# A change to a kernel

A Trainium2 kernel in Tile for eight cores. Each change is traced through the code before it is run; then its result is given, and at the end why.

## The inputs

From the reference program:

~~~python
kernel_name = 'mk_audio_tower_d1_tok_audfeat768_r4_e9f6dd'
~~~

The reference program's inputs, by name, type and shape, before any split over the cores:

~~~text
x: bfloat16 [8, 1024, 192]
L0_tok_w: bfloat16 [192, 1]
L0_tok_b: bfloat16 [1]
L0_attn_Wq: bfloat16 [4, 192, 192]
L0_attn_bq: bfloat16 [4, 192]
L0_attn_Wk: bfloat16 [4, 192, 192]
L0_attn_bk: bfloat16 [4, 192]
L0_attn_Wv: bfloat16 [4, 192, 192]
L0_attn_bv: bfloat16 [4, 192]
L0_attn_Wc: bfloat16 [4, 192, 192]
L0_attn_bc: bfloat16 [4, 192]
L0_attn_Wo: bfloat16 [4, 192, 192]
L0_attn_bo: bfloat16 [4, 192]
L0_attn_g1: bfloat16 [4, 192]
L0_attn_b1: bfloat16 [4, 192]
L0_attn_Wi: bfloat16 [4, 192, 768]
L0_attn_bi: bfloat16 [4, 768]
L0_attn_Wo2: bfloat16 [4, 768, 192]
L0_attn_bo2: bfloat16 [4, 192]
L0_attn_g2: bfloat16 [4, 192]
L0_attn_b2: bfloat16 [4, 192]
L0_ffn_enc_w: bfloat16 [192, 64]
L0_ffn_enc_b: bfloat16 [64]
L0_ffn_sw_w: bfloat16 [64, 8]
L0_ffn_sw_b: bfloat16 [8]
L0_ffn_w1: bfloat16 [8, 192, 64]
L0_ffn_b1: bfloat16 [8, 64]
L0_ffn_w2: bfloat16 [8, 64, 192]
L0_ffn_b2: bfloat16 [8, 192]
~~~

## The kernel

This version passes the check below. Lines that stand in the diff are not repeated here, as marked.

~~~python
import math
from concourse import bass, mybir
import concourse.tile as tile
F32 = mybir.dt.float32
BF = mybir.dt.bfloat16
HF = mybir.dt.float16
I32 = mybir.dt.int32
AF = mybir.ActivationFunctionType
ALU = mybir.AluOpType
AX = mybir.AxisListType
L, H, D, DH, F = 4, 12, 192, 16, 768
NTOK, S = 1024, 717
NB = 6
HW = (384, 333)
QS = 384
ROWS = (128, 128, 128, 128, 128, 77)
BETA_STANDIN = 0.6
HP = 6
def input_shard_spec():
    return {"x": (("core_a", "core_b", "hbm"), None, None)}
class K:
    def __init__(self, tc, ins, outs):
        self.tc, self.nc, self.ins, self.outs = tc, tc.nc, ins, outs
    def mm(self, out, lhsT, rhs, start, stop):
        self.nc.tensor.matmul(out, lhsT=lhsT, rhs=rhs, start=start, stop=stop)
    def tr_(self, out, in_, ident):
        self.nc.tensor.transpose(out, in_, ident)
    def st(self, shape, dt, name):
        return self.cp.tile(shape, dt, name=name)
    def t_bank(self):
        return self.pp.tile([128, 512], F32, tag="t", bufs=2, name="t_ps")
    def s_bank(self):
        return self.pp.tile([128, 2, 512], F32, tag="s", bufs=2, name="s_ps")
    def tr_bank(self, dt):
        return self.pp.tile([128, 1024], dt, tag="tr", bufs=1, name="tr_ps")
    def dma(self, out, in_):
        self.ndma = getattr(self, "ndma", 0) + 1
        (self.nc.sync, self.nc.gpsimd)[self.ndma % 2].dma_start(out=out, in_=in_)
# ... lines 39 to 60 stand in the diff
        nc, ins = self.nc, self.ins
        st = self.st
        self.x_sb = self.sp.tile([128, 8, D], BF, name="x_sb")
        xv = ins["x"][0].rearrange("(p j) d -> p j d", j=8)
        nc.sync.dma_start(out=self.x_sb[:, 0:4], in_=xv[:, 0:4])
        self.w_b = self.sp.tile([128, D], BF, name="w_b")
        nc.scalar.dma_start(out=self.w_b[:], in_=ins["L0_tok_w"][:, 0].partition_broadcast(128))
        nc.scalar.dma_start(out=self.x_sb[:, 4:8], in_=xv[:, 4:8])
        self.tokb = st([128, 1], BF, "tokb")
        nc.gpsimd.dma_start(out=self.tokb[:], in_=ins["L0_tok_b"][:].partition_broadcast(128))
        self.idf = st([128, 128], F32, "idf")
        nc.gpsimd.memset(self.idf[:], 0.0)
        nc.gpsimd.affine_select(out=self.idf[:], in_=self.idf[:], pattern=[[-1, 128]], compare_op=ALU.not_equal,
                                fill=1.0, base=0, channel_multiplier=1)
        self.idh = st([128, 128], HF, "idh")
        self.idb = st([128, 128], BF, "idb")
        self.dI = st([128, 128], HF, "dI")
        self.m2 = self.sp.tile([128, 8, 128], BF, name="m2")
        nc.gpsimd.memset(self.m2[:], 0.5)
        nc.gpsimd.affine_select(out=self.m2[:], in_=self.m2[:], pattern=[[0, 8], [-1, 128]], compare_op=ALU.is_gt,
                                fill=-0.5, base=0, channel_multiplier=1)
        self.m8 = st([128, 8, 8], F32, "m8")
        nc.gpsimd.memset(self.m8[:], 1.0)
        nc.gpsimd.affine_select(out=self.m8[:], in_=self.m8[:], pattern=[[1, 8], [-1, 8]], compare_op=ALU.is_gt,
                                fill=0.0, base=0, channel_multiplier=0)
        self.iota = self.sp.tile([128, 768], HF, name="iota")
        nc.gpsimd.iota(self.iota[:], pattern=[[1, 768]], base=0, channel_multiplier=0, allow_small_or_imprecise_dtypes=True)
        self.mhalf = st([128, 3], F32, "mhalf")
        nc.gpsimd.memset(self.mhalf[:], -0.5)
        self.iota8 = st([128, 3, 8], F32, "iota8")
        nc.gpsimd.iota(self.iota8[:], pattern=[[0, 3], [1, 8]], base=0, channel_multiplier=0, allow_small_or_imprecise_dtypes=True)
# ... lines 92 to 143 stand in the diff
        self.cn = [st([128, 3, H, 32], BF, "cn")] * 2
        for h in range(1):
            z.memset(self.qn[h][:, :, :, 16:], 0.0)
            z.memset(self.kn[h][:, :, :, 16:], 0.0)
            z.memset(self.kn[h][:, :, :, 16:17], 1.0)
            z.memset(self.cn[h][:, :, :, 16:], 0.0)
        self.onesb = st([128, 128], BF, "onesb")
        z.memset(self.onesb[:], 1.0)
        self.Kms = [st([128, H], F32, f"Kms{p}") for p in range(2)]
        self.recs = st([128, L, 2, HP, 12], F32, "recs")
        self.h_nat = st([128, NB, D], BF, "h_nat")
        self.out_nat = st([128, NB, D], BF, "out_nat")
    def e_tiles(self):
        st = lambda sh, dt, nm: self.ep.tile(sh, dt, name=nm)
# ... lines 158 to 176 stand in the diff
        nc.vector.tensor_copy(self.idb[:], self.idf[:])
        nc.vector.tensor_scalar(self.dI[:], self.idf[:], 1.0 - math.exp(-1.0), None, op0=ALU.mult)
        self.sel = self.st([8, 512], BF, "sel")
        nc.gpsimd.memset(self.sel[:], 1.0)
        nc.gpsimd.affine_select(out=self.sel[:], in_=self.sel[:], pattern=[[1, 512]], compare_op=ALU.is_ge,
                                fill=0.0, base=0, channel_multiplier=-64)
        nc.gpsimd.affine_select(out=self.sel[:], in_=self.sel[:], pattern=[[-1, 512]], compare_op=ALU.is_ge,
# ... lines 184 to 194 stand in the diff
        s = wp.tile([128, 8], F32, name="s", bufs=1)
        for j0 in (0, 4):
            nc.vector.tensor_tensor(prod[:, j0:j0 + 4], self.x_sb[:, j0:j0 + 4],
                                    self.w_b[:].unsqueeze(1).broadcast_to([128, 4, D]), op=ALU.mult)
            nc.vector.tensor_reduce(s[:, j0:j0 + 4], prod[:, j0:j0 + 4], axis=AX.X, op=ALU.add)
        nc.vector.tensor_scalar(s[:], s[:], self.tokb[:], None, op0=ALU.add)
        ns = wp.tile([128, 8], F32, name="ns", bufs=1)
        nc.vector.tensor_scalar(ns[:], s[:], -1.0, None, op0=ALU.mult)
        sB = wp.tile([128, 8, 128], F32, name="sB", bufs=1)
        nc.vector.tensor_copy(sB[:], s[:].unsqueeze(2).broadcast_to([128, 8, 128]))
        srow = self.s_bank()
        sr = srow[:].rearrange("p a b -> p (a b)")
        for j in range(8):
            self.tr_(sr[:, j * 128:(j + 1) * 128], sB[:, j], self.idf[:])
        SS = wp.tile([128, 8], F32, name="SS", bufs=1)
        TC = wp.tile([128, 8], F32, name="TC", bufs=1)
        for j in range(8):
            jk = wp.tile([128, 1024], BF, name="jk", bufs=2)
            nc.scalar.activation(jk[:], sr, AF.Sign, bias=ns[:, j:j + 1], accum_out=SS[:, j:j + 1])
            jk2 = wp.tile([128, 1024], BF, name="jk2", bufs=2)
            nc.vector.scalar_tensor_tensor(jk2[:], sr, s[:, j:j + 1], self.m2[:].rearrange("p a b -> p (a b)"),
                                           op0=ALU.is_equal, op1=ALU.mult, accum_out=TC[:, j:j + 1])
        eq = wp.tile([128, 8, 8], F32, name="eq", bufs=1)
        nc.vector.tensor_tensor(eq[:], s[:].unsqueeze(2).broadcast_to([128, 8, 8]),
                                s[:].unsqueeze(1).broadcast_to([128, 8, 8]), op=ALU.is_equal)
        nc.vector.tensor_tensor(eq[:], eq[:], self.m8[:], op=ALU.mult)
        cr = wp.tile([128, 8], F32, name="cr", bufs=1)
        nc.vector.tensor_reduce(cr[:], eq[:], axis=AX.X, op=ALU.add)
        nc.vector.tensor_tensor(TC[:], TC[:], cr[:], op=ALU.add)
        rank = wp.tile([128, 8], F32, name="rank", bufs=1)
        nc.vector.tensor_scalar(SS[:], SS[:], 0.5, 512.0, op0=ALU.mult, op1=ALU.add)
        nc.vector.tensor_tensor(rank[:], SS[:], TC[:], op=ALU.add)
        oh = wp.tile([128, 8, 768], BF, name="oh", bufs=1)
        for j in range(8):
            nc.vector.tensor_scalar(oh[:, j], self.iota[:], rank[:, j:j + 1], None, op0=ALU.is_equal)
        for half in range(2):
            ys = [self.t_bank(), self.t_bank()]
            for lb in range(3):
                y = ys[lb // 2][:, (lb % 2) * D:(lb % 2 + 1) * D]
                b = half * 3 + lb
                for j in range(8):
                    self.mm(y, oh[:, j, b * 128:(b + 1) * 128], self.x_sb[:, j], j == 0, j == 7)
            hn = self.h_nat[:, half * 3:half * 3 + 3]
            nc.vector.tensor_copy(hn[:, 0:2], ys[0][:, 0:2 * D].rearrange("p (a d) -> p a d", a=2))
            nc.vector.tensor_copy(hn[:, 2], ys[1][:, 0:D])
            yv = [hn[:, 0], hn[:, 1], hn[:, 2]]
            self.ln_T(yv, half, 1e-5, None, self.xT[half])
    def ln_T(self, ys, half, eps, gb, dst):
        nc, wp = self.nc, self.wp
        n = HW[half]
        st6 = wp.tile([128, 3, 6], F32, name="st6", bufs=2)
        mv = wp.tile([128, 3, 2], F32, name="mv", bufs=2)
        for lb in range(3):
            nc.vector.bn_stats(st6[:, lb], ys[lb])
        for lb in range(3):
            nc.vector.bn_aggr(mv[:, lb], st6[:, lb])
        rstd = wp.tile([128, 3], F32, name="rstd", bufs=2)
        nc.gpsimd.tensor_scalar(rstd[:], mv[:, :, 1], eps, None, op0=ALU.add)
        nc.gpsimd.tensor_tensor(rstd[:], rstd[:], self.mhalf[:], op=ALU.pow)
        z = wp.tile([128, 3, D], HF, name="z16", bufs=2)
        for lb in range(3):
            nc.vector.tensor_scalar(z[:, lb], ys[lb], mv[:, lb, 0:1], rstd[:, lb:lb + 1],
                                    op0=ALU.subtract, op1=ALU.mult)
        self.toT(z, half, gb, dst)
    def toT(self, z, half, gb, dst):
        nc = self.nc
        n = HW[half]
        tr = self.tr_bank(HF)
# ... lines 263 to 279 stand in the diff
        p = l % 2
        n = HW[half]
        xA, xB = self.xT[half]
        qn, kn, cn, V = self.qn[half], self.kn[half], self.cn[half], self.V[p][half]
        craw = wp.tile([128, 3, D], BF, name="craw", bufs=1)
        hd = lambda a: a.rearrange("p (h d) -> p h d", d=DH)
        for lb in range(3):
            cs = slice(lb * 128, lb * 128 + 128)
            t1 = self.t_bank()
            self.mm(t1[:, 0:384], xA[:, cs], self.lw[l]["WA"][:, 0:2].rearrange("p m n -> p (m n)"), True, False)
            self.mm(t1[:, 0:384], xB[:, cs], self.lw[l]["WB"][:, 0:2].rearrange("p m n -> p (m n)"), False, True)
            nc.vector.tensor_copy(craw[:, lb], t1[:, 0:D])
            nc.vector.tensor_copy(kn[:, lb, :, 0:DH], hd(t1[:, D:2 * D]))
            t2 = self.t_bank()
            self.mm(t2[:, 0:384], xA[:, cs], self.lw[l]["WA"][:, 2:4].rearrange("p m n -> p (m n)"), True, False)
# ... lines 295 to 300 stand in the diff
        if half == 0:
            sqk = wp.tile([128, 3, H, DH], BF, name="sqk", bufs=1)
            nc.gpsimd.tensor_tensor(sqk[:], kn[:, :, :, 0:DH], kn[:, :, :, 0:DH], op=ALU.mult)
            t = self.t_bank()
            for lb in range(3):
                self.mm(t[:, 0:D], self.onesb[:], sqk[:, lb].rearrange("p h d -> p (h d)"), lb == 0, lb == 2)
            nc.vector.tensor_reduce(self.Kms[p][:], hd(t[:, 0:D]), axis=AX.X, op=ALU.add)
        nc.gpsimd.tensor_tensor(sqc[:], craw[:], craw[:], op=ALU.mult)
        nc.vector.tensor_reduce(nrm[:, 0], sqc[:].rearrange("p b (h d) -> p b h d", d=DH), axis=AX.X, op=ALU.add)
        nc.gpsimd.tensor_tensor(sqq[:], qn[:, :, :, 0:DH], qn[:, :, :, 0:DH], op=ALU.mult)
        nc.vector.tensor_reduce(nrm[:, 1], sqq[:], axis=AX.X, op=ALU.add)
        nc.vector.tensor_tensor(nrm[:, 1], nrm[:, 1], self.Kms[p][:].unsqueeze(1).broadcast_to([128, 3, H]), op=ALU.mult)
        nf = nrm[:].rearrange("p a b h -> p (a b h)")
        y = wp.tile([128, 72], F32, name="nwt", bufs=2)
        xh = wp.tile([128, 72], F32, name="xh", bufs=2)
        tt = wp.tile([128, 72], F32, name="tt", bufs=2)
        nc.vector.tensor_scalar(y[:].bitcast(I32), nf.bitcast(I32), -0.5, 1597463007.0, op0=ALU.mult, op1=ALU.add)
        nc.vector.tensor_scalar(xh[:], nf, -0.5, None, op0=ALU.mult)
        for _ in range(2):
            nc.vector.tensor_tensor(tt[:], y[:], y[:], op=ALU.mult)
            nc.vector.tensor_tensor(tt[:], tt[:], xh[:], op=ALU.mult)
            nc.vector.scalar_tensor_tensor(y[:], tt[:], 1.5, y[:], op0=ALU.add, op1=ALU.mult)
        nc.vector.tensor_tensor(cn[:, :, :, 0:DH], craw[:].rearrange("p b (h d) -> p b h d", d=DH),
                                y[:, 0:36].rearrange("p (b h) -> p b h", h=H).unsqueeze(3).broadcast_to([128, 3, H, DH]),
# ... lines 325 to 330 stand in the diff
                for lb in range(3):
# ... lines 332 to 339 stand in the diff
                for lb in range(3):
                    nr = ROWS[half * 3 + lb]
                    self.tr_(tr[:, gi * QS + lb * 128:gi * QS + lb * 128 + nr],
                             cn[0:nr, lb, 4 * g:4 * g + 4].rearrange("p h d -> p (h d)"), self.idb[0:nr, 0:nr])
# ... lines 344 to 403 stand in the diff
        av = acc[:, 0:204].rearrange("p (h l m d) -> p h l m d", h=2, l=3, m=2)
        i2 = hp % 2
        for hh in range(2):
            h = 2 * hp + hh
            for lb in range(3):
                cs = slice(lb * 128, lb * 128 + 128)
                for m in range(2):
                    ops = []
                    for r in range(NB):
                        kh, rl = r // 3, r % 3
                        kr = ROWS[r]
                        if m == 1:
                            e = ((self.E2AA[hp], self.E2AB[i2]), (self.E2BA[i2], self.E2BB[i2]))[kh][qh][0:kr, rl, hh, cs]
# ... lines 417 to 431 stand in the diff
                    for i, (a, b) in enumerate(ops):
                        self.mm(av[:, hh, lb, m], a, b, i == 0, i == len(ops) - 1)
        af = acc[:, 0:204].rearrange("p (c d) -> p c d", d=17)
        rec = self.recs[:, l, qh, hp]
        nc.vector.reciprocal(rec, af[:, :, 16])
        cm = self.wp.tile([128, 2, 3, 2, DH], F32, name="cm", bufs=2)
        nc.vector.tensor_tensor(cm[:].rearrange("p h l m d -> p (h l m) d"), af[:, :, 0:DH],
                                rec.unsqueeze(2).broadcast_to([128, 12, DH]), op=ALU.mult)
        o = self.ctx[qh][:, :, 2 * hp * DH:(2 * hp + 2) * DH].rearrange("p l (h d) -> p h l d", h=2)
        nc.vector.tensor_tensor(o, cm[:, :, :, 0], cm[:, :, :, 1], op=ALU.add)
    def tail(self, l, half):
        nc, wp = self.nc, self.wp
# ... lines 444 to 449 stand in the diff
        ys = [ts[lb // 2][:, (lb % 2) * D:(lb % 2 + 1) * D] for lb in range(3)]
        for lb in range(3):
            cs = slice(lb * 128, lb * 128 + 128)
            self.mm(ys[lb], xB[:, cs], self.lw[l]["RBo"][:], True, False)
# ... lines 454 to 466 stand in the diff
            cs = slice(lb * 128, lb * 128 + 128)
            self.mm(ys[lb], aB[:, cs], self.lw[l]["RBo2"][:], True, False)
# ... lines 469 to 475 stand in the diff
        xA, xB = self.xT[half]
        tA, tB = self.aT[half]
        ts = [self.t_bank(), self.t_bank()]
        ys = [ts[lb // 2][:, (lb % 2) * D:(lb % 2 + 1) * D] for lb in range(3)]
        for lb in range(3):
# ... lines 481 to 498 stand in the diff
        lg = wp.tile([128, 3, 8], F32, name="lg", bufs=2)
        nc.vector.tensor_copy(lg[:].rearrange("p a e -> p (a e)"), t[:, 0:24])
        mx = wp.tile([128, 3], F32, name="mx", bufs=2)
        nc.vector.tensor_reduce(mx[:], lg[:], axis=AX.X, op=ALU.max)
        df = wp.tile([128, 3, 8], F32, name="df", bufs=2)
# ... lines 504 to 509 stand in the diff
        nc.vector.reciprocal(sm[:], sm[:])
        ix = wp.tile([128, 3, 8], F32, name="ix", bufs=2)
        nc.vector.tensor_scalar(ix[:], df[:], 0.0, 100.0, op0=ALU.is_lt, op1=ALU.mult)
        nc.vector.tensor_tensor(ix[:], ix[:], self.iota8[:], op=ALU.add)
        mi = wp.tile([128, 3], F32, name="mi", bufs=2)
        nc.vector.tensor_reduce(mi[:], ix[:], axis=AX.X, op=ALU.min)
        nc.vector.tensor_tensor(ix[:], ix[:], mi[:].unsqueeze(2).broadcast_to([128, 3, 8]), op=ALU.is_equal)
        gt = wp.tile([128, 3, 8], HF, name="gt", bufs=2)
        nc.vector.tensor_tensor(gt[:], ix[:], sm[:].unsqueeze(2).broadcast_to([128, 3, 8]), op=ALU.mult)
# ... lines 519 to 533 stand in the diff
            nc.vector.tensor_tensor(hg[:, c, 0:n], h1[:, 0:n], t[:, 0:n], op=ALU.mult)
        ts = [self.t_bank(), self.t_bank()]
        ys = [ts[lb // 2][:, (lb % 2) * D:(lb % 2 + 1) * D] for lb in range(3)]
        for lb in range(3):
            cs = slice(lb * 128, lb * 128 + 128)
# ... lines 539 to 544 stand in the diff
        nc.vector.tensor_tensor(on[:, 2], ts[1][:, 0:D], h2[:, 2], op=ALU.add)
    def run(self):
        tc = self.tc
        with tc.sbuf_pool(name="const", bufs=1) as self.cp, tc.sbuf_pool(name="lw", bufs=2) as self.lp, \
                tc.sbuf_pool(name="work", bufs=2) as self.wp, tc.psum_pool(name="psum", bufs=1) as self.pp:
            with tc.sbuf_pool(name="sel", bufs=1) as self.sp:
                self.load()
                self.consts2()
# ... lines 553 to 594 stand in the diff
        every = gp.__enter__().tile([128, 8, NB * D], BF, name="every")
        mine = self.out_nat
        with tc.collective(replica_groups=[list(range(8))], shared_outs=[every[:]], sems=1) as cc:
            (recv,) = cc.sems
            cc.remote_dma_broadcast_einops(every[:], mine[:].rearrange("p b d -> p (b d)"), remote_sem=recv,
                                           repeat="R p f -> S p R f")
            cc.wait_inc(recv, 16, acquire=[every[:]])
        out = self.outs[0]
        ev = every[:].rearrange("p r (b d) -> p r b d", b=NB)
        for r in range(8):
            eng = (nc.sync, nc.scalar, nc.gpsimd)[r % 3]
            eng.dma_start(out=out[r, 0:640, :].rearrange("(b p) d -> p b d", p=128), in_=ev[:, r, 0:5])
            eng.dma_start(out=out[r, 640:S, :], in_=ev[0:77, r, 5])
        gp.__exit__(None, None, None)
def kernel(tc, ins, outs):
    K(tc, ins, outs).run()
~~~

## The check

Each version is built for the chip and then run in the instruction-level simulator with its race detector on. The run must end, and the outputs must be finite and agree with the reference within bounds. A version can fail by a data race, a semaphore race, a deadlock, NaN or inf, wrong values, a read of memory that it has not written, or a refusal by the build. The simulator fills memory that was never written with NaN and refuses most reads of bytes that still belong to an earlier tile. Tile gives a tile its slot at its first write; tiles of one tag take their slots in the order in which the code first writes them, while other ready work may be reordered; a deadlock over slots is found when the kernel is built.

## Change 1, to the kernel above

~~~diff
--- before.py
+++ after.py
@@ -39,22 +39,24 @@
     def load_layer(self, l):
         ins, dma = self.ins, self.dma
         w = {}
-        for nm, shape in (("WA", [128, 4, D]), ("WB", [65, 4, D]), ("WoA", [128, D]), ("WoB", [64, D]), ("RBo", [65, D]),
-                          ("RBo2", [65, D]), ("WiA", [128, F]), ("WiB", [64, F]), ("W2", [128, 6, D])):
-            w[nm] = self.lp.tile(shape, BF, name="w" + nm, bufs=2)
+        for nm, shape in (("WA", [128, 4, D]), ("WB", [128, 4, D]), ("WoA", [128, D]), ("WoB", [128, D]), ("RBo", [128, D]),
+                          ("RBo2", [128, D]), ("WiA", [128, F]), ("WiB", [128, F]), ("W2", [128, 6, D])):
+            w[nm] = self.lp.tile(shape, BF, name="w" + nm, bufs=1)
+        for nm in ("WB", "WoB", "RBo", "RBo2", "WiB"):
+            self.nc.gpsimd.memset(w[nm][0:64], 0.0)
         for m, nm in enumerate(("c", "k", "q", "v")):
             a = ins["L0_attn_W" + nm]
             dma(w["WA"][:, m], a[l, 0:128, :])
-            dma(w["WB"][0:64, m], a[l, 128:192, :])
-            dma(w["WB"][64:65, m], ins["L0_attn_b" + nm][l:l + 1, :])
+            dma(w["WB"][64:128, m], a[l, 128:192, :])
+            dma(w["WB"][0:1, m], ins["L0_attn_b" + nm][l:l + 1, :])
         dma(w["WoA"][:], ins["L0_attn_Wo"][l, 0:128, :])
-        dma(w["WoB"][:], ins["L0_attn_Wo"][l, 128:192, :])
+        dma(w["WoB"][64:128], ins["L0_attn_Wo"][l, 128:192, :])
         for r, nm in ((w["RBo"], "bo"), (w["RBo2"], "bo2")):
-            self.nc.gpsimd.memset(r[0:64, 0:128], 0.0)
-            self.nc.gpsimd.tensor_copy(r[0:64, 128:192], self.idf[0:64, 0:64])
-            dma(r[64:65], ins["L0_attn_" + nm][l:l + 1, :])
+            self.nc.gpsimd.memset(r[64:128, 0:128], 0.0)
+            self.nc.gpsimd.tensor_copy(r[64:128, 128:192], self.idf[64:128, 64:128])
+            dma(r[0:1], ins["L0_attn_" + nm][l:l + 1, :])
         dma(w["WiA"][:], ins["L0_attn_Wi"][l, 0:128, :])
-        dma(w["WiB"][:], ins["L0_attn_Wi"][l, 128:192, :])
+        dma(w["WiB"][64:128], ins["L0_attn_Wi"][l, 128:192, :])
         dma(w["W2"][:], ins["L0_attn_Wo2"][l].rearrange("(k p) n -> p k n", p=128))
         self.lw[l] = w
     def load(self):
@@ -92,52 +94,66 @@
         dma = self.dma
         self.lw = {}
         self.load_layer(0)
+        z = nc.gpsimd
+        self.RX = st([128, D], BF, "RX")
+        z.memset(self.RX[:], 0.0)
+        z.tensor_copy(self.RX[64:128, 128:192], self.idf[64:128, 64:128])
         pv = st([64, 128], BF, "pvrows")
-        pw = st([32, 64], BF, "pwrows")
+        pw = st([32, 128], BF, "pwrows")
         nc.vector.memset(pv[:], 0.0)
         nc.vector.memset(pw[:], 0.0)
         dma(pv[0:24, :], ins["L0_attn_bi"][:, :].rearrange("l (k p) -> (l k) p", p=128))
         for i, nm in enumerate(("g1", "b1", "g2", "b2")):
             a = ins["L0_attn_" + nm]
             dma(pv[24 + 4 * i:28 + 4 * i, :], a[:, 0:128])
-            dma(pw[4 * i:4 * i + 4, :], a[:, 128:192])
+            dma(pw[4 * i:4 * i + 4, 64:128], a[:, 128:192])
         dma(pv[40:44, :], ins["L0_ffn_b1"][:, :].rearrange("(c e) r -> c (e r)", e=2))
-        dma(pw[16:17, :], ins["L0_ffn_enc_b"][:].unsqueeze(0))
+        dma(pw[16:17, 0:64], ins["L0_ffn_enc_b"][:].unsqueeze(0))
         self.pvrows, self.pwrows = pv, pw
         self.encA = st([128, 64], BF, "encA")
-        self.encB = st([64, 64], BF, "encB")
+        self.encB = st([128, 64], BF, "encB")
+        z.memset(self.encB[0:64], 0.0)
         dma(self.encA[:], ins["L0_ffn_enc_w"][0:128, :])
-        dma(self.encB[:], ins["L0_ffn_enc_w"][128:192, :])
+        dma(self.encB[64:128], ins["L0_ffn_enc_w"][128:192, :])
         self.sw = st([65, 8], BF, "sw")
         dma(self.sw[0:64, :], ins["L0_ffn_sw_w"][:, :])
         dma(self.sw[64:65, :], ins["L0_ffn_sw_b"][:].unsqueeze(0))
         self.w1A = st([128, 8, 64], BF, "w1A")
-        self.w1B = st([64, 8, 64], BF, "w1B")
+        self.w1B = st([128, 8, 64], BF, "w1B")
+        z.memset(self.w1B[0:64], 0.0)
         w1 = ins["L0_ffn_w1"]
         dma(self.w1A[:], w1[:, 0:128, :].rearrange("e d r -> d e r"))
-        dma(self.w1B[:], w1[:, 128:192, :].rearrange("e d r -> d e r"))
+        dma(self.w1B[64:128], w1[:, 128:192, :].rearrange("e d r -> d e r"))
         self.w2 = st([128, 4, D], BF, "w2")
         dma(self.w2[:], ins["L0_ffn_w2"][:, :, :].rearrange("(c e) r d -> (e r) c d", e=2))
         self.b2 = st([8, D], BF, "b2")
         dma(self.b2[:], ins["L0_ffn_b2"][:, :])
         z = nc.gpsimd
-        self.xT = [(st([128, QS], HF, f"xTA{h}"), st([65, QS], HF, f"xTB{h}")) for h in range(2)]
-        self.aT = [(st([128, QS], HF, "aTA"), st([65, QS], HF, "aTB"))] * 2
-        self.cxT = [(st([128, QS], HF, "cxTA"), st([64, QS], HF, "cxTB"))] * 2
+        self.xT = [(st([128, QS], HF, f"xTA{h}"), st([128, QS], HF, f"xTB{h}")) for h in range(2)]
+        self.aT = [(st([128, QS], HF, "aTA"), st([128, QS], HF, "aTB"))] * 2
+        self.cxT = [(st([128, QS], HF, "cxTA"), st([128, QS], HF, "cxTB"))] * 2
         self.hT = [st([128, 6, QS], HF, "hT")] * 2
         for A, B in (self.xT[0], self.xT[1], self.aT[0]):
             z.memset(A[:, 320:], 0.0)
-            z.memset(B[0:64, 320:], 0.0)
-            z.memset(B[64:65, :], 1.0)
-        qk1, c1, v1 = st([128, 3, 2, QS], HF, "qkTB"), st([128, 3, QS], BF, "cTB"), st([128, 3, H, 17], HF, "VB")
-        self.qkT = [[st([128, 3, 2, QS], HF, f"qkTA{p}"), qk1] for p in range(2)]
+            z.memset(B[:], 0.0)
+            z.memset(B[0:1, :], 1.0)
+        z.memset(self.cxT[0][0][:, 320:], 0.0)
+        z.memset(self.cxT[0][1][:], 0.0)
+        k1, c1, v1 = st([128, 3, QS], HF, "kTB"), st([128, 3, QS], BF, "cTB"), st([128, 3, H, 17], HF, "VB")
+        self.kT = [[st([128, 3, QS], HF, f"kTA{p}"), k1] for p in range(2)]
+        self.qT = [st([128, 3, QS], HF, f"qT{h}") for h in range(2)]
+        self.qM = st([128, 3, 4, QS], HF, "qM")
+        self.cM = st([128, 3, 4, QS], BF, "cM")
+        z.memset(self.qM[:], 0.0)
+        z.memset(self.cM[:], 0.0)
+        z.memset(self.qT[1][:, :, 320:], 0.0)
         self.cT = [[st([128, 3, QS], BF, f"cTA{p}"), c1] for p in range(2)]
         self.V = [[st([128, 3, H, 17], HF, f"VA{p}"), v1] for p in range(2)]
         for p in range(2):
             for h in range(2 - p):
                 z.memset(self.V[p][h][:, :, :, 16:17], 2.0)
                 if h:
-                    z.memset(self.qkT[p][h][:, :, :, 320:], 0.0)
+                    z.memset(self.kT[p][h][:, :, 320:], 0.0)
                     z.memset(self.cT[p][h][:, :, 320:], 0.0)
         self.qn = [st([128, 3, H, 32], HF, "qn")] * 2
         self.kn = [st([128, 3, H, 32], HF, "kn")] * 2
@@ -158,19 +174,18 @@
         z = self.nc.gpsimd
         self.E2AA = [st([128, 3, 2, QS], BF, f"E2AA{i}") for i in range(HP)]
         self.E1AA = [st([128, 2, 768], HF, f"E1AA{i}") for i in range(HP)]
-        self.E1TAA = [st([128, 2, 3, 128], HF, f"E1TAA{i}") for i in range(HP)]
+        self.ET = [st([128, 12, 128], HF, f"ET{i}") for i in range(2)]
         self.E1AB = [st([128, 3, 2, QS], HF, f"E1AB{i}") for i in range(HP)]
         self.G = [st([128, 3, 2, QS], BF, f"G{i}") for i in range(4)]
         self.E2BA = self.E2AB = [self.G[0], self.G[2]]
         self.E2BB = [self.G[1], self.G[3]]
-        self.E1BB = [st([128, 2, 704], HF, f"E1BB{i}") for i in range(2)]
-        self.E1TBB = [st([128, 2, 3, 128], HF, f"E1TBB{i}") for i in range(2)]
+        self.E1BB = [st([128, 2, 768], HF, f"E1BB{i}") for i in range(2)]
         for t in self.E1AB + self.G:
             z.memset(t[:, :, :, 332:], 1.0)
         for t in self.E1BB:
-            z.memset(t[:, :, 614:], 1.0)
+            z.memset(t[:], 1.0)
     def e1tba(self, i):
-        return self.G[2 * i + 1][:].bitcast(HF).rearrange("p r h (l k) -> p r h l k", l=3)
+        return self.G[2 * i + 1][:].bitcast(HF).rearrange("p r h (l k) -> p (r h l) k", l=3)
     def consts2(self):
         nc = self.nc
         nc.vector.tensor_copy(self.idh[:], self.idf[:])
@@ -184,11 +199,11 @@
                                 fill=0.0, base=63, channel_multiplier=64)
         tr = self.tr_bank(BF)
         self.tr_(tr[:, 0:64], self.pvrows[:, :], self.idb[0:64, 0:64])
-        self.tr_(tr[0:64, 64:96], self.pwrows[:, :], self.idb[0:32, 0:32])
+        self.tr_(tr[:, 64:96], self.pwrows[:, :], self.idb[0:32, 0:32])
         self.pc = self.st([128, 64], F32, "pc")
-        self.pd = self.st([64, 32], F32, "pd")
+        self.pd = self.st([128, 32], F32, "pd")
         nc.vector.tensor_copy(self.pc[:], tr[:, 0:64])
-        nc.vector.tensor_copy(self.pd[:], tr[0:64, 64:96])
+        nc.vector.tensor_copy(self.pd[:], tr[:, 64:96])
     def select(self):
         nc, wp = self.nc, self.sp
         prod = wp.tile([128, 8, D], F32, name="prod", bufs=1)
@@ -263,17 +278,17 @@
         for lb in range(3):
             nr = ROWS[half * 3 + lb]
             self.tr_(tr[:, lb * 128:lb * 128 + nr], z[0:nr, lb, 0:128], self.idh[0:nr, 0:nr])
-            self.tr_(tr[0:64, 384 + lb * 128:384 + lb * 128 + nr], z[0:nr, lb, 128:192], self.idh[0:nr, 0:nr])
+            self.tr_(tr[:, 384 + lb * 128:384 + lb * 128 + nr], z[0:nr, lb, 64:192], self.idh[0:nr, 0:nr])
         if gb is None:
             nc.vector.tensor_copy(dst[0][:, 0:n], tr[:, 0:n])
-            nc.vector.tensor_copy(dst[1][0:64, 0:n], tr[0:64, 384:384 + n])
+            nc.vector.tensor_copy(dst[1][64:128, 0:n], tr[64:128, 384:384 + n])
         else:
             l, gi = gb
             a, b = 24 + 4 * gi + l, 28 + 4 * gi + l
             nc.vector.tensor_scalar(dst[0][:, 0:n], tr[:, 0:n], self.pc[:, a:a + 1], self.pc[:, b:b + 1],
                                     op0=ALU.mult, op1=ALU.add)
             a, b = 4 * gi + l, 4 * gi + 4 + l
-            nc.vector.tensor_scalar(dst[1][0:64, 0:n], tr[0:64, 384:384 + n], self.pd[:, a:a + 1], self.pd[:, b:b + 1],
+            nc.vector.tensor_scalar(dst[1][64:128, 0:n], tr[64:128, 384:384 + n], self.pd[64:128, a:a + 1], self.pd[64:128, b:b + 1],
                                     op0=ALU.mult, op1=ALU.add)
     def qkvc(self, l, half):
         nc, wp = self.nc, self.wp
@@ -295,6 +310,7 @@
             self.mm(t2[:, 0:384], xB[:, cs], self.lw[l]["WB"][:, 2:4].rearrange("p m n -> p (m n)"), False, True)
             nc.vector.tensor_scalar(qn[:, lb, :, 0:DH], hd(t2[:, 0:D]), 0.25, None, op0=ALU.mult)
             nc.vector.tensor_copy(V[:, lb, :, 0:DH], hd(t2[:, D:2 * D]))
+            yield
         sqc = wp.tile([128, 3, D], BF, name="sqc", bufs=1)
         sqq = wp.tile([128, 3, H, DH], BF, name="sqq", bufs=1)
         nrm = wp.tile([128, 2, 3, H], F32, name="nrm", bufs=2)
@@ -325,6 +341,7 @@
                                 op=ALU.mult)
         nc.vector.scalar_tensor_tensor(qn[:, :, :, DH], nrm[:, 1], -BETA_STANDIN / math.sqrt(HW[0]),
                                        y[:, 36:72].rearrange("p (b h) -> p b h", h=H), op0=ALU.mult, op1=ALU.mult)
+        yield
         for g in range(3):
             tr = self.tr_bank(HF)
             for ti, src in ((0, qn), (1, kn)):
@@ -332,8 +349,9 @@
                     nr = ROWS[half * 3 + lb]
                     self.tr_(tr[:, ti * QS + lb * 128:ti * QS + lb * 128 + nr],
                              src[0:nr, lb, 4 * g:4 * g + 4].rearrange("p h d -> p (h d)"), self.idh[0:nr, 0:nr])
-            nc.vector.tensor_copy(self.qkT[p][half][:, g, :, 0:n],
-                                  tr[:, 0:768].rearrange("p (t q) -> p t q", t=2)[:, :, 0:n])
+            nc.vector.tensor_copy(self.qT[half][:, g, 0:n], tr[:, 0:n])
+            nc.vector.tensor_copy(self.kT[p][half][:, g, 0:n], tr[:, QS:QS + n])
+            yield
         for gs in ((0, 1), (2,)):
             tr = self.tr_bank(BF)
             for gi, g in enumerate(gs):
@@ -344,60 +362,51 @@
             ng = len(gs)
             nc.vector.tensor_copy(self.cT[p][half][:, gs[0]:gs[0] + ng, 0:n],
                                   tr[:, 0:ng * QS].rearrange("p (t q) -> p t q", t=ng)[:, :, 0:n])
+    def masks(self, which, l, half):
+        src = self.qT[half] if which == "q" else self.cT[l % 2][half]
+        dst = self.qM if which == "q" else self.cM
+        for a in range(4):
+            ps = slice(32 * a, 32 * a + 32)
+            self.nc.sync.dma_start(out=dst[ps, :, a], in_=src[ps])
     def hsl(self, hp, hh):
-        a = 2 * (hp % 2) + hh
-        return hp // 2, slice(32 * a, 32 * a + 32)
+        return hp // 2, 2 * (hp % 2) + hh
     def sc2(self, l, hp, kh, qh, dst):
         p, n = l % 2, HW[qh]
         for rl in range(3):
             s = self.s_bank()
             for hh in range(2):
-                g, ps = self.hsl(hp, hh)
-                self.mm(s[:, hh, 0:n], self.qkT[p][kh][ps, g, 1, rl * 128:rl * 128 + 128],
-                        self.qkT[p][qh][ps, g, 0, 0:n], True, True)
+                g, a = self.hsl(hp, hh)
+                self.mm(s[:, hh, 0:n], self.kT[p][kh][:, g, rl * 128:rl * 128 + 128],
+                        self.qM[:, g, a, 0:n], True, True)
             self.nc.scalar.activation(dst[:, rl, :, 0:n], s[:, :, 0:n], AF.Exp)
+            yield
     def sc1(self, l, hp, kh, qh, dst):
         p, n = l % 2, HW[qh]
         if kh != qh:
             for rl in range(3):
                 s = self.s_bank()
                 for hh in range(2):
-                    g, ps = self.hsl(hp, hh)
-                    self.mm(s[:, hh, 0:n], self.cT[p][kh][ps, g, rl * 128:rl * 128 + 128],
-                            self.cT[p][qh][ps, g, 0:n], True, True)
+                    g, a = self.hsl(hp, hh)
+                    self.mm(s[:, hh, 0:n], self.cT[p][kh][:, g, rl * 128:rl * 128 + 128],
+                            self.cM[:, g, a, 0:n], True, True)
                 self.nc.scalar.activation(dst[:, rl, :, 0:n], s[:, :, 0:n], AF.Exp, scale=-1.0)
+                yield
             return
-        off = 0
-        for rls in ((0,), (1, 2)):
-            s = self.s_bank()
-            for hh in range(2):
-                g, ps = self.hsl(hp, hh)
-                o = 0
-                for rl in rls:
-                    w = n - rl * 128
-                    self.mm(s[:, hh, o:o + w], self.cT[p][kh][ps, g, rl * 128:rl * 128 + 128],
-                            self.cT[p][qh][ps, g, rl * 128:n], True, True)
-                    o += w
-            self.nc.scalar.activation(dst[:, :, off:off + o], s[:, :, 0:o], AF.Exp, scale=-1.0)
-            off += o
-    def e1off(self, half, rl):
-        n = HW[half]
-        return (0, n, 2 * n - 128)[rl]
-    def sym_diag(self, half, src, dst):
-        tr = self.tr_bank(HF)
+        s = self.s_bank()
         for hh in range(2):
-            for i, (rl, ll) in enumerate(((1, 0), (2, 0), (2, 1))):
-                o = self.e1off(half, ll) + (rl - ll) * 128
-                self.tr_(tr[:, (hh * 3 + i) * 128:(hh * 3 + i + 1) * 128], src[:, hh, o:o + 128], self.idh[:])
-        self.nc.vector.tensor_copy(dst[:].rearrange("p a b c -> p (a b c)"), tr[:, 0:768])
-    def sym_off(self, src, dst):
-        for rl in range(3):
-            tr = self.tr_bank(HF)
-            for hh in range(2):
-                for ll in range(3):
-                    self.tr_(tr[:, (hh * 3 + ll) * 128:(hh * 3 + ll + 1) * 128],
-                             src[:, ll, hh, rl * 128:rl * 128 + 128], self.idh[:])
-            self.nc.vector.tensor_copy(dst[:, rl].rearrange("p a b c -> p (a b c)"), tr[:, 0:768])
+            g, a = self.hsl(hp, hh)
+            self.mm(s[:, hh, 0:n], self.cT[p][kh][:, g, 0:128], self.cM[:, g, a, 0:n], True, True)
+        self.nc.scalar.activation(dst[:, :, 0:n], s[:, :, 0:n], AF.Exp, scale=-1.0)
+        yield
+        s = self.s_bank()
+        for hh in range(2):
+            g, a = self.hsl(hp, hh)
+            self.mm(s[:, hh, 0:256], self.cT[p][kh][:, g, 128:256], self.cM[:, g, a, 128:384], True, True)
+            self.mm(s[:, hh, 256:n], self.cT[p][kh][:, g, 256:384], self.cM[:, g, a, 256:n], True, True)
+        self.nc.scalar.activation(dst[:, :, QS:QS + n], s[:, :, 0:n], AF.Exp, scale=-1.0)
+        yield
+    def sym(self, src, dst, nblk):
+        self.nc.sync.dma_start_transpose(out=dst, in_=src)
     def pv(self, l, hp, qh):
         nc, p = self.nc, l % 2
         acc = self.pp.tile([128, 512], F32, tag="pv", bufs=1, name="pv_ps")
@@ -417,15 +426,15 @@
                         elif kh == qh:
                             if rl <= lb:
                                 src = (self.E1AA[hp], self.E1BB[i2])[qh]
-                                o = self.e1off(qh, rl) + (lb - rl) * 128
+                                o = (0, 384, 640)[rl] + (lb - rl) * 128
                                 e = src[0:kr, hh, o:o + 128]
                             else:
-                                src = (self.E1TAA[hp], self.E1TBB[i2])[qh]
-                                e = src[0:kr, hh, {(1, 0): 0, (2, 0): 1, (2, 1): 2}[(rl, lb)]]
+                                src = self.ET[i2]
+                                e = src[0:kr, hh * 6 + {(1, 0): 1, (2, 0): 2, (2, 1): 4}[(rl, lb)]]
                         elif kh == 0:
                             e = self.E1AB[hp][0:kr, rl, hh, cs]
                         else:
-                            e = self.e1tba(i2)[0:kr, rl, hh, lb]
+                            e = self.e1tba(i2)[0:kr, (lb * 2 + hh) * 3 + rl]
                         ops.append((e, self.V[p][kh][0:kr, rl, h]))
                     if m == 0:
                         ops.append((self.dI[:], self.V[p][qh][:, lb, h]))
@@ -444,6 +453,7 @@
         n = HW[half]
         cA, cB = self.cxT[half]
         self.toT(self.ctx[half], half, None, (cA, cB))
+        yield
         xA, xB = self.xT[half]
         aA, aB = self.aT[half]
         ts = [self.t_bank(), self.t_bank()]
@@ -454,13 +464,16 @@
             self.mm(ys[lb][:, 0:128], xA[:, cs], self.idb[:], False, False)
             self.mm(ys[lb], cA[:, cs], self.lw[l]["WoA"][:], False, False)
             self.mm(ys[lb], cB[:, cs], self.lw[l]["WoB"][:], False, True)
+        yield
         self.ln_T(ys, half, 1e-12, (l, 0), (aA, aB))
+        yield from self.pad(8)
         hT = self.hT[half]
         for k in range(6):
             t = self.t_bank()
             self.mm(t[:, 0:n], self.lw[l]["WiA"][:, k * 128:k * 128 + 128], aA[:, 0:n], True, False)
-            self.mm(t[:, 0:n], self.lw[l]["WiB"][:, k * 128:k * 128 + 128], aB[0:64, 0:n], False, True)
+            self.mm(t[:, 0:n], self.lw[l]["WiB"][:, k * 128:k * 128 + 128], aB[:, 0:n], False, True)
             nc.scalar.activation(hT[:, k, 0:n], t[:, 0:n], AF.Gelu, bias=self.pc[:, l * 6 + k:l * 6 + k + 1])
+        yield
         ts = [self.t_bank(), self.t_bank()]
         ys = [ts[lb // 2][:, (lb % 2) * D:(lb % 2 + 1) * D] for lb in range(3)]
         for lb in range(3):
@@ -469,7 +482,9 @@
             self.mm(ys[lb][:, 0:128], aA[:, cs], self.idb[:], False, False)
             for k in range(6):
                 self.mm(ys[lb], hT[:, k, cs], self.lw[l]["W2"][:, k], False, k == 5)
+        yield
         self.ln_T(ys, half, 1e-12, (l, 2), (xA, xB))
+        yield
     def moe(self, half):
         nc, wp = self.nc, self.wp
         n = HW[half]
@@ -481,18 +496,21 @@
             cs = slice(lb * 128, lb * 128 + 128)
             self.mm(ys[lb], self.idb[:], self.h_nat[:, half * 3 + lb], True, False)
             self.mm(ys[lb][:, 0:128], xA[:, cs], self.idb[:], False, False)
-            self.mm(ys[lb][:, 128:192], xB[0:64, cs], self.idb[0:64, 0:64], False, True)
-        h2 = wp.tile([128, 3, D], F32, name="h2", bufs=1)
+            self.mm(ys[lb], xB[:, cs], self.RX[:], False, True)
+        h2 = self.E2AA[half][:].rearrange("p a b c -> p (a b c)")[:, 0:6 * D].bitcast(F32).rearrange("p (a d) -> p a d", a=3)
+        yield from self.pad(4)
         nc.scalar.activation(h2[:, 0:2].rearrange("p a d -> p (a d)"), ts[0][:, 0:2 * D], AF.Copy)
         nc.scalar.activation(h2[:, 2], ts[1][:, 0:D], AF.Copy)
         self.ln_T([h2[:, lb] for lb in range(3)], half, 1e-5, None, (tA, tB))
+        yield from self.pad(4)
         t = self.t_bank()
         self.mm(t[0:64, 0:n], self.encA[:], tA[:, 0:n], True, False)
-        self.mm(t[0:64, 0:n], self.encB[:], tB[0:64, 0:n], False, True)
-        eT = wp.tile([65, QS], HF, name="eT", bufs=2)
+        self.mm(t[0:64, 0:n], self.encB[:], tB[:, 0:n], False, True)
+        e1 = self.E1AA[2 + half][:].rearrange("p a b -> p (a b)")
+        eT = e1[0:65, 0:QS]
         nc.gpsimd.memset(eT[64:65, :], 1.0)
         nc.gpsimd.memset(eT[0:64, 320:], 0.0)
-        nc.vector.tensor_scalar(eT[0:64, 0:n], t[0:64, 0:n], self.pd[:, 16:17], None, op0=ALU.add)
+        nc.vector.tensor_scalar(eT[0:64, 0:n], t[0:64, 0:n], self.pd[0:64, 16:17], None, op0=ALU.add)
         t = self.t_bank()
         for lb in range(3):
             self.mm(t[:, lb * 8:lb * 8 + 8], eT[:, lb * 128:lb * 128 + 128], self.sw[:], True, True)
@@ -504,6 +522,7 @@
         mxb = mx[:].unsqueeze(2).broadcast_to([128, 3, 8])
         nc.vector.tensor_tensor(df[:], lg[:], mxb, op=ALU.subtract)
         ex = wp.tile([128, 3, 8], F32, name="ex", bufs=2)
+        yield from self.pad(6)
         nc.scalar.activation(ex[:].rearrange("p a e -> p (a e)"), df[:].rearrange("p a e -> p (a e)"), AF.Exp)
         sm = wp.tile([128, 3], F32, name="sm", bufs=2)
         nc.vector.tensor_reduce(sm[:], ex[:], axis=AX.X, op=ALU.add)
@@ -519,15 +538,16 @@
         tr = self.tr_bank(HF)
         for lb in range(3):
             self.tr_(tr[0:8, lb * 128:lb * 128 + 128], gt[:, lb], self.idh[:])
-        gT = wp.tile([8, QS], HF, name="gT", bufs=2)
-        nc.vector.tensor_copy(gT[:], tr[0:8, 0:QS])
-        hg = wp.tile([128, 4, QS], HF, name="hg", bufs=1)
+        gT = e1[0:8, QS:2 * QS]
+        nc.vector.tensor_copy(gT, tr[0:8, 0:QS])
+        yield from self.pad(6)
+        hg = self.E1AA[half][:].rearrange("p a (b c) -> p (a b) c", b=2)
         nc.gpsimd.memset(hg[:, :, 320:], 0.0)
         for c in range(4):
             t = self.t_bank()
             self.mm(t[:, 0:n], self.w1A[:, 2 * c:2 * c + 2].rearrange("p e r -> p (e r)"), tA[:, 0:n], True, False)
-            self.mm(t[:, 0:n], self.w1B[:, 2 * c:2 * c + 2].rearrange("p e r -> p (e r)"), tB[0:64, 0:n], False, True)
-            h1 = wp.tile([128, QS], HF, name="h1", bufs=2)
+            self.mm(t[:, 0:n], self.w1B[:, 2 * c:2 * c + 2].rearrange("p e r -> p (e r)"), tB[:, 0:n], False, True)
+            h1 = e1[:, (2 + c % 2) * QS:(3 + c % 2) * QS]
             nc.scalar.activation(h1[:, 0:n], t[:, 0:n], AF.Gelu, bias=self.pc[:, 40 + c:41 + c])
             t = self.t_bank()
             self.mm(t[:, 0:n], self.sel[:, c * 128:c * 128 + 128], gT[:, 0:n], True, True)
@@ -539,6 +559,7 @@
             self.mm(ys[lb], gT[:, cs], self.b2[:], True, False)
             for c in range(4):
                 self.mm(ys[lb], hg[:, c, cs], self.w2[:, c], False, c == 3)
+        yield
         on = self.out_nat[:, half * 3:half * 3 + 3]
         nc.vector.tensor_tensor(on[:, 0:2].rearrange("p a d -> p (a d)"), ts[0][:, 0:2 * D],
                                 h2[:, 0:2].rearrange("p a d -> p (a d)"), op=ALU.add)
@@ -553,42 +574,73 @@
                 self.select()
             with tc.sbuf_pool(name="E", bufs=1) as self.ep:
                 self.e_tiles()
-                for half in range(2):
-                    self.qkvc(0, half)
-                for l in range(L):
-                    self.layer(l)
+                self.bg, self.tick = [], 0
+                with tc.manual_schedule(engines={mybir.EngineType.Activation}):
+                    for half in range(2):
+                        for _ in self.qkvc(0, half):
+                            pass
+                    for l in range(L):
+                        self.layer(l)
+                    self.bg_flush()
             self.gather()
+    def pad(self, n):
+        for _ in range(n):
+            yield
+    def fill(self, gen):
+        for _ in gen:
+            self.bg_step()
+    def bg_step(self):
+        self.tick += 1
+        while self.bg:
+            try:
+                w = next(self.bg[0])
+            except StopIteration:
+                self.bg.pop(0)
+                continue
+            break
+    def bg_flush(self):
+        while self.bg:
+            for _ in self.bg.pop(0):
+                pass
+    def post(self, l, half):
+        yield from self.tail(l, half)
+        if l < L - 1:
+            yield from self.qkvc(l + 1, half)
+        else:
+            yield from self.moe(half)
     def layer(self, l):
+        self.ctx = [self.wp.tile([128, 3, D], HF, name=f"ctx{h}", bufs=1) for h in range(2)]
+        self.masks("q", l, 0)
+        self.masks("c", l, 0)
+        for hp in range(HP):
+            self.fill(self.sc1(l, hp, 0, 0, self.E1AA[hp]))
+            self.fill(self.sc2(l, hp, 0, 0, self.E2AA[hp]))
+        self.bg_flush()
         if l < L - 1:
             self.load_layer(l + 1)
-        self.ctx = [self.wp.tile([128, 3, D], HF, name=f"ctx{h}", bufs=1) for h in range(2)]
-        for hp in range(HP):
-            self.sc2(l, hp, 0, 0, self.E2AA[hp])
-            self.sc1(l, hp, 0, 0, self.E1AA[hp])
-            self.sym_diag(0, self.E1AA[hp], self.E1TAA[hp])
+        self.masks("c", l, 1)
         for hp in range(HP):
             i2 = hp % 2
-            self.sc1(l, hp, 0, 1, self.E1AB[hp])
-            self.sym_off(self.E1AB[hp], self.e1tba(i2))
-            self.sc2(l, hp, 1, 0, self.E2BA[i2])
-            self.pv(l, hp, 0)
-        self.tail(l, 0)
-        if l < L - 1:
-            self.qkvc(l + 1, 0)
-        else:
-            self.moe(0)
+            self.fill(self.sc1(l, hp, 0, 1, self.E1AB[hp]))
+            self.sym(self.E1AA[hp][:].rearrange("p h c -> p (h c)"), self.ET[i2][:], 12)
+            self.sym(self.E1AB[hp][:].rearrange("p r h c -> p (r h c)"), self.e1tba(i2), 18)
+            self.fill(self.sc2(l, hp, 1, 0, self.E2BA[i2]))
+            if hp:
+                self.pv(l, hp - 1, 0)
+        self.pv(l, HP - 1, 0)
+        self.masks("q", l, 1)
+        self.bg.append(self.post(l, 0))
         for hp in range(HP):
             i2 = hp % 2
-            self.sc2(l, hp, 0, 1, self.E2AB[i2])
-            self.sc2(l, hp, 1, 1, self.E2BB[i2])
-            self.sc1(l, hp, 1, 1, self.E1BB[i2])
-            self.sym_diag(1, self.E1BB[i2], self.E1TBB[i2])
-            self.pv(l, hp, 1)
-        self.tail(l, 1)
-        if l < L - 1:
-            self.qkvc(l + 1, 1)
-        else:
-            self.moe(1)
+            self.fill(self.sc1(l, hp, 1, 1, self.E1BB[i2]))
+            self.sym(self.E1BB[i2][:].rearrange("p h c -> p (h c)"), self.ET[i2][:], 12)
+            self.fill(self.sc2(l, hp, 0, 1, self.E2AB[i2]))
+            self.fill(self.sc2(l, hp, 1, 1, self.E2BB[i2]))
+            if hp:
+                self.pv(l, hp - 1, 1)
+        self.pv(l, HP - 1, 1)
+        self.bg_flush()
+        self.bg.append(self.post(l, 1))
     def gather(self):
         tc, nc = self.tc, self.nc
         gp = self.tc.sbuf_pool(name="gath", bufs=1)
~~~

### Trace

1. The hunks, in order.
   - `load_layer`: five weights widen to 128 rows, with the 64-row part moved to 64:128 and the bias to row 0. `bufs=2` becomes `bufs=1`.
   - `load`: adds `RX`, `kT`, `qT`, `qM`, `cM`. `encB`, `w1B`, `pw`, `xT`, `aT` and `cxT` get 128 rows.
   - `e_tiles`: `E1TAA`/`E1TBB` become two `ET` tiles [128,12,128], and `E1BB` becomes [128,2,768].
   - `consts2`, `toT`: the second transpose fills 128 PSUM rows, and in `toT` it takes columns 64:192.
   - `qkvc`, `tail`, `moe`: become generators with `yield`. `moe` places `h2`, `eT`, `gT`, `hg`, `h1` in E tiles.
   - `masks`, `sc1`, `sc2`, `sym`: 32-row operands become masked 128-row ones, and PE transposes become `dma_start_transpose`.
   - `pv`: block indices.
   - `run`, `layer`: manual order on Activation, a background list `bg`, lazy `post`, and `self.ctx` created first in `layer`.

2. Weights: do the moved rows agree? `xT` B has `z.memset(B[:], 0.0)`, then ones in row 0 and data in 64:128. `WB` has zeros in 0:64, the bias DMA in row 0 and weights in 64:128. So the contraction over 128 rows gives data plus bias. `RBo` has zeros in 0:64, its bias in row 0, zeros in [64:128, 0:128] and the identity in [64:128, 128:192]. `self.idf[64:128, 64:128]` is the identity block, so this equals the old result. `RX` has a zero row 0, so no bias enters. `WoB`, `WiB`, `encB` and `w1B` are zeroed in 0:64, so the ones row meets zeros.

3. Weight slots with `bufs=1`: is there a cycle? `load_layer(l + 1)` stands after `self.bg_flush()`. The readers of `WA`/`WB` of layer l are `qkvc(l,0)` and `qkvc(l,1)`, and both are emitted by then. The readers of `RBo`, `WoA`, `WiA` and `W2` are the tails of layer l, emitted later, so the new tiles' first writes must wait for them. Does any tail of l need those new tiles? `tail(l,1)` reads `lw[l]`, and what runs before it, `qkvc(l+1,0)`, reads only `WA`/`WB` of l+1. The Activation order holds the first layer l+1 exps before the tail's Gelus, and those exps need `qkvc` and the masks, not the tail. No printed dependency closes a cycle, since other ready work may pass the waiting writes.

4. `toT`: `tr[:, 384 + ...]` from `z[0:nr, lb, 64:192]` has 128 columns, so 128 PSUM rows. Rows 64:128 hold features 128:192, which matches `dst[1][64:128, 0:n]`. `pd[64:128]` comes from `pw[..., 64:128]`. Consistent.

5. `masks` copies `src[ps]` to `dst[ps, :, a]`, with the other rows zero from `load`. Summing over 128 rows then picks head a. For half 1, `qT[1]` and `cT[1]` have columns 320: zeroed first. `qT[0]` has n = 384, so every column is written.

6. `sc1`, same half: the first group fills 0:n. The second places 256 columns and then n-256 at `QS:QS + n`. For half 0 that ends at 768; for half 1, 256+77 = 333 and it ends at 717 of 768, with the rest set to 1.0. `pv` offsets `(0, 384, 640)` agree. `sym` turns 1536 columns into 12 blocks. Index 1 is (0,1), 2 is (0,2), and 4 is column 512 = 384+128, which is (1,2). The cross case has 2304 = 18x128 columns, and the index `(lb * 2 + hh) * 3 + rl` matches `p (r h l) k`. All transposes go out on the SP queue, so there is one transposing stream, and 2-byte data with 128 partitions meets the constraints the Trainium skill gives under DMA Transpose.

7. `moe(0)` runs in the background of layer 3's second part and writes `E2AA[0]`, `E1AA[0]` and `E1AA[2]`. Does `pv(3, hp, 1)` read them? With qh=1 it picks `E2AB`/`E2BB`, `E1AB`, `E1BB` and `ET`, so there is no clash.

8. Background generators: which state do they read, and when? `post(l, 1)` is appended by `self.bg.append(self.post(l, 1))` as the last line of `layer(l)`. Calling a generator function runs none of its body; the body starts at the first `next(self.bg[0])` in `bg_step`, or in `bg_flush`. For `post(0, 1)` that is in `layer(1)`, at the first yield of `self.fill(self.sc1(1, 0, 0, 0, ...))`.

9. The first line of `layer(1)` is `self.ctx = [self.wp.tile([128, 3, D], HF, name=f"ctx{h}", bufs=1) for h in range(2)]`. It runs before any `fill`, so `self.ctx` already names layer 1's tiles. Then `tail(0, 1)` evaluates `self.toT(self.ctx[half], half, None, (cA, cB))` with half = 1, which is layer 1's `ctx1`.

10. Who writes layer 1's `ctx1` before that? The only printed writer is in `pv`: `o = self.ctx[qh][:, :, ...]` with qh = 1, in the third loop of `layer(1)`. The read is emitted in the first loop, because `toT` stands ahead of the first `yield` of `tail`. Layer 0's `ctx1`, holding the six head pairs' results, is never read. Could an argument carry the old tile? `post(self, l, half)` and `tail(self, l, half)` pass only numbers. Could the flush at the end of `layer(0)` have started it? `self.bg_flush()` stands before the append, so it can drain at most `post(0, 0)`.

11. The contrast confirms it. `post(l, 0)` starts inside its own layer, so `self.ctx[0]` is right. `post(3, 1)` is drained by `self.bg_flush()` in `run` with no new `layer` call, so it is right too. `post(0,1)`, `post(1,1)` and `post(2,1)` all read the next layer's unwritten `ctx1`.

12. How does it appear? The transposes `self.tr_(tr[:, ...], z[0:nr, lb, 0:128], ...)` read a tile with no earlier write. A tile gets its slot at its first write, so these bytes are unwritten for that tile or belong to the older `ctx1`. Either is a refused read. NaN would follow only if the read went through, and a build refusal is possible if a read of a slotless tile is stopped there.

13. Weighing: the weight slots of step 3 are only a possible trouble, whereas the read in steps 9 and 10 occurs on every schedule, since the tracing order is fixed by Python. The forecast is a failure by a read of `ctx1` before anything wrote it, met at layer 1's first background step.

Verdict before the run: it reads memory that it has not written, or goes out of bounds (chance of passing: 4 in 100).

### Result

The version failed with a data race.

~~~text
concourse.bass_interp.WorkerRaceCondition: Worker process crashed during simulation: 1 (exit code 1), 2 (exit code 1), 3 (exit code 1), 4 (exit code 1), 5 (exit code 1), 6 (exit code 1), 7 (exit code 1), 8 (exit code 1)
Worker 1 raised bass_rust.RaceCondition: Single-core race (core 0)
WRITE(ctx1_691) without proper synchronization with prior op READ(ctx1_2460) which is PE instruction #2559, but this WRITE is only synchronized with PE instructions through #2546.
Prior Instruction I-11032 :  PE Ldweights in=[dt.float16@ctx1_2460_set:[[576, 128], [1, 128]]] is_transpose=True tile_size=(128, 128) tile_position=(0, 0)  layer=timed_kernel
Current Instruction I-2257 : DVE TensorTensor wait:S[DVE_88]>=216 out=[dt.float16@ctx1_691_set+96:[[576, 128], [16, 2], [192, 3], [1, 16]]] in=[dt.float32@cm_2255_set:[[192, 128], [32, 6], [1, 16]], dt.float32@cm_2255_set+16:[[192, 128], [32, 6], [1, 16]]] op=AluOpType.add  update:S[DVE_88]++1 layer=timed_kernel
Prior Instruction Traceback:
File "kernel.py", line 662, in kernel
K(tc, ins, outs).run()
File "kernel.py", line 583, in run
self.layer(l)
File "kernel.py", line 616, in layer
self.fill(self.sc1(l, hp, 0, 0, self.E1AA[hp]))
File "kernel.py", line 591, in fill
self.bg_step()
File "kernel.py", line 596, in bg_step
w = next(self.bg[0])
File "kernel.py", line 606, in post
yield from self.tail(l, half)
File "kernel.py", line 455, in tail
self.toT(self.ctx[half], half, None, (cA, cB))
File "kernel.py", line 280, in toT
self.tr_(tr[:, lb * 128:lb * 128 + nr], z[0:nr, lb, 0:128], self.idh[0:nr, 0:nr])
~~~

## Trying a fix

Steps 8 to 10 found this. `ctx1_2460` is layer 1's unwritten tile, read by PE #2559 in `tail(0, 1)`; nothing ties that read to `ctx1_691`, likely layer 0's, whose writer I-2257 (offset 96, head pair 3) meets it. The name must be rebound only after the flush.

~~~diff
--- before.py
+++ after.py
@@ -610,5 +610,4 @@
             yield from self.moe(half)
     def layer(self, l):
-        self.ctx = [self.wp.tile([128, 3, D], HF, name=f"ctx{h}", bufs=1) for h in range(2)]
         self.masks("q", l, 0)
         self.masks("c", l, 0)
@@ -617,4 +616,5 @@
             self.fill(self.sc2(l, hp, 0, 0, self.E2AA[hp]))
         self.bg_flush()
+        self.ctx = [self.wp.tile([128, 3, D], HF, name=f"ctx{h}", bufs=1) for h in range(2)]
         if l < L - 1:
             self.load_layer(l + 1)
~~~

The background `tail(l, 1)` is traced before the rebinding, so it reads the tile that the six calls of `pv` wrote; every writer of the new pair is traced after it. No tile is added and the space total stays. The tail now truly waits for `pv(l, 5, 1)`, which could expose a slot cycle with the single weight buffers under the fixed Activation order, or a fault in the masked operands. No printed line shows either, so passing is likelier. Chance of passing: 77 in 100.

The patched version passed the check.

The pass confirms that `tail(l, 1)` now finds the tile that its own layer filled, and that no slot cycle or second fault lay behind the race; the patched version was not run on a chip. The patch cures the fault and keeps the background work and the single weight buffers. "The name must be rebound only after the flush" is too strict: passing the old tile to `post` when it is appended would also do.

## Why change 1 failed

Calling a generator function runs none of its body, and an attribute such as `self.ctx[half]` is looked up when the line that names it runs, not when the generator is made. This comes from the code. Before the change `self.tail(l, 1)` was a plain call inside `layer(l)`, so it ended before the next rebinding.

A chip could be harmed: nothing orders the tail's transposes after `pv`'s writes into the shared slot, so they can take an unfinished context.

The trace in hindsight. Steps 8 to 11 found the cause. Step 12 went wrong: "Either is a refused read." It assumed that a read of an unwritten tile is stopped as such. It did not ask what a read ahead of its tile's first write does in a `bufs=1` slot shared with an older `ctx1`, whose writes by `pv` then stand unordered against that read. The printed `name=f"ctx{h}", bufs=1` showed that the tiles share one slot. Which of the two reports comes first is not settled by the printed code alone.

Step 3's possible slot cycle did not occur: the failing version got past the build, and the patched version passed with the tail's true wait for `pv` in place. Step 13 and the verdict repeat step 12's error: they name an unwritten read where the run reports a race. Step 1 also says that `pw` gets 128 rows; it keeps 32 rows and gets 128 columns, which does not affect the cause. Two more slips do not affect it either. Step 2 has a ones row meet the zeros of `WoB`, but its partner, `cxT`'s B tile, is zeroed and gets no ones row. Step 10 puts the writer with qh = 1 in the third loop, but the call for the last head pair, `self.pv(l, HP - 1, 1)`, stands just after it.

To carry over. When straight-line calls become generators that start later, check each attribute that their bodies look up, from the first `next` on, against every rebinding between the call that makes the generator and that lookup. If the rebound tile shares a one-slot tag, the early read may be reported as a race with writes of the older tile, as it was here.
